# A change to a kernel

A Trainium2 kernel in raw Bass. Each change is traced through the code before it is run; then its result is given, and at the end why.

## The inputs

From the reference program:

~~~python
kernel_name = 'mk_gnn_ffn_d2_gnn_r16_6b0e25'
~~~

The reference program's inputs, by name, type and shape:

~~~text
x: float32 [1250, 768]
src: int32 [40000]
dst: int32 [40000]
L0_gnn_W1s: float32 [768, 768]
L0_gnn_b1s: float32 [768]
L0_gnn_W1d: float32 [768, 768]
L0_gnn_b1d: float32 [768]
L0_gnn_attn1: float32 [8, 96]
L0_gnn_ln1_w: float32 [768]
L0_gnn_ln1_b: float32 [768]
L0_gnn_Wos: float32 [768, 768]
L0_gnn_bos: float32 [768]
L0_gnn_Wod: float32 [768, 768]
L0_gnn_bod: float32 [768]
L0_gnn_attno: float32 [1, 768]
L0_gnn_lno_w: float32 [768]
L0_gnn_lno_b: float32 [768]
L0_ffn_phi: float32 [768, 32, 32]
L0_ffn_scale: float32 [1]
L0_ffn_w1: float32 [32, 768, 192]
L0_ffn_b1: float32 [32, 192]
L0_ffn_w2: float32 [32, 192, 768]
L0_ffn_b2: float32 [32, 768]
L1_gnn_W1: float32 [768, 768]
L1_gnn_b1: float32 [768]
L1_gnn_W2: float32 [768, 768]
L1_gnn_b2: float32 [768]
L1_ffn_router_w: float32 [768, 8]
L1_ffn_router_b: float32 [8]
L1_ffn_w1: float32 [8, 768, 1152]
L1_ffn_b1: float32 [8, 1152]
L1_ffn_w2: float32 [8, 1152, 768]
L1_ffn_b2: float32 [8, 768]
~~~

## The kernel

This version passes the check below. Parts that the changes do not touch are left out, as marked.

~~~python
from contextlib import ExitStack
import concourse.bass as bass
from concourse import mybir
ALU = mybir.AluOpType
ACT = mybir.ActivationFunctionType
AX = mybir.AxisListType
F32 = mybir.dt.float32
I32 = mybir.dt.int32
U32 = mybir.dt.uint32
FR = mybir.dt.float32r
F16, BF16 = mybir.dt.float16, mybir.dt.bfloat16
U16 = mybir.dt.uint16
P = 128
NODES, D = 1250, 768
NB = -(-NODES // P)
ROWS = NB * P
LAST = NODES - (NB - 1) * P
KD = D // P
EDGES = 40000
WIDE, NARROW = 4, P // 4
WIDE_GROUPS = -(-EDGES // (P * WIDE))
WIDE_BLOCKS = -(-NODES // NARROW)
WIDE_VISITS = WIDE_GROUPS + WIDE_BLOCKS - 1
# ... lines 24 to 33 stand in the diff
assert VQ <= P
PAIR_VISITS = -(-EDGES // (2 * P)) + NB - 1
PAIR_RING = 8
# ... lines 37 to 41 left out
HEADS = 8
BANK = 512
ds = bass.ds
# ... lines 45 to 49 left out
class Chain:
    def __init__(self, eng, sem):
        self.eng, self.sem, self.base, self.i, self.per, self.n = eng, sem, 0, None, 0, 0
# ... lines 53 to 59 left out
    def __call__(self, ins):
        ins.then_inc(self.sem, 1)
        self.n += 1
        at = self.base + self.n
        self.eng.wait_ge(self.sem, at if self.i is None else self.i * self.per + at)
        return ins
class Scope(ExitStack):
# ... lines 67 to 74 left out
    def sb(self, name, shape, dt=F32):
        return self.enter_context(self.nc.sbuf_tensor(f"{self.name}_{name}", shape, dt))
    def ps(self, name, shape):
        return self.enter_context(self.nc.psum_tensor(f"{self.name}_{name}", shape, F32))
    def sem(self, name):
        self.sems.append(self.nc.alloc_semaphore(f"{self.name}_{name}"))
        return self.sems[-1]
def head_width(heads):
    he = D // heads + 3
# ... lines 84 to 88 left out
def layer_norms(nc, dve, chain, H, X, W, weight=None, bias=None, row=None, dealt=False, scale=None, st=None):
# ... lines 90 to 96 left out
        last = nc.vector.bn_aggr(W.mv[:, b, :], st[:, b])
# ... lines 98 to 110 left out
    for b in range(NB):
        to, at = H[:, b, :], X[:, b, 0:D]
        if dealt:
            to, at = to.rearrange("p (k q) -> p k q", k=KD), at.rearrange("p (q k) -> p k q", k=KD)
        last = nc.vector.tensor_scalar(to, at, W.mv[:, b, 0:1], W.rstd[:, b:b + 1], ALU.subtract, ALU.mult)
# ... lines 116 to 126 left out
def inverse_roots(nc, dve, chain, W, val, root, out):
    W.n += 1
    dve.sem_inc(W.s_val, 1)
# ... lines 130 to 135 left out
def square_roots(nc, act, W, val, root):
    W.m += 1
    act.wait_ge(W.s_val, W.m)
# ... lines 139 to 145 stand in the diff
        tile_no, unit = c.sb("tile_no", [TQ, 4], I32), c.sb("unit", [TQ, 4], I32)
        tile_nof, unitf = c.sb("tile_nof", [TQ, 4]), c.sb("unitf", [TQ, 4])
        rest, restf = c.sb("rest", [TQ, 4], I32), c.sb("restf", [TQ, 4])
        start = c.sb("start", [TQ, 3, 4])
        steps = c.sb("steps", [P, NEAR_LIST])
        visit_no = c.sb("visit_no", [VQ, VN])
        before = [c.sb(f"before{n}", [TQ, 4, visits], BF16) for n, (_, _, visits) in enumerate(LISTS)]
        ones, onesb = c.sb("ones", [P, P]), c.sb("onesb", [P, P], BF16)
        near_hot, pair_hot = c.sb("near_hot", [TQ, 4, NEAR_LIST]), c.sb("pair_hot", [TQ, 4, PAIR_VISITS, 2])
# ... lines 155 to 159 left out
        blocks = c.sb("blocks", [1, NEAR_VISITS])
# ... lines 161 to 165 left out
        near_u, pair_u = psU[:, 0:NEAR_LIST], psU[:, NEAR_LIST:NEAR_LIST + PAIR_VISITS]
# ... lines 167 to 172 left out
        s_gi, s_id, s_iota, s_cast, s_v = (c.sem(n) for n in ("gi", "ident", "iota", "cast", "v"))
        s_before, s_units, s_hot, s_lists, s_local = (c.sem(n) for n in ("before", "units", "hot", "listed", "local"))
# ... lines 175 to 177 left out
        def _(sp):
            sp.wait_ge(s_zero, 2)
            for j, e, s_e in ((1, dst, s_dst), (0, src, s_src)):
# ... lines 181 to 183 left out
                sp.dma_start(rows[whole:whole + 1, j, 3, 0:full - whole * P], e[3 * TQ * P + whole * P:EDGES].rearrange("(t p) -> t p", t=1)).then_inc(s_e, 16)
            sp.wait_ge(s_zero, 3)
            sp.dma_start(R.X[:, 0:NB - 1, :], x[0:(NB - 1) * P, :].rearrange("(b p) d -> p b d", p=P)).then_inc(s_x, 16)
            sp.dma_start(R.X[0:LAST, NB - 1, :], x[(NB - 1) * P:NODES, :]).then_inc(s_x, 16)
# ... lines 188 to 196 left out
        def _(pool):
# ... lines 198 to 200 left out
            nc.gpsimd.iota(steps[:], [[1, NEAR_LIST]], 0, 0, **lax).then_inc(s_iota, 1)
            nc.gpsimd.iota(visit_no[:], [[VQ, VN]], 0, 1, **lax).then_inc(s_iota, 1)
            nc.gpsimd.iota(R.minus_near[:], [[1, 1]], 0, -1, **lax).then_inc(s_iota, 1)
# ... lines 204 to 208 left out
        def _(dve):
# ... lines 210 to 217 left out
            nc.vector.memset(R.X[:, NB - 1, :], 0.0).then_inc(s_zero, 1)
            dve.wait_ge(s_gi, 1)
# ... lines 220 to 226 stand in the diff
                nc.vector.tensor_single_scalar(unit[:], firsts, bits, ALU.arith_shift_right)
                chain(nc.vector.tensor_single_scalar(rest[:], tile_no[:], tiles - 1, ALU.bitwise_and))
# ... lines 229 to 233 left out
                for q in range(4):
                    last = nc.vector.tensor_scalar(before[n][:, q, :], steps[0:TQ, 0:visits], start[:, n, q:q + 1], None, ALU.is_ge)
# ... lines 236 to 256 left out
                nc.vector.tensor_scalar(R.turn[:, q], pair_tile[0:VQ].rearrange("p v k -> p (v k)"), near_tile[:, q:q + 1], None, ALU.is_equal)
            chain(nc.vector.tensor_tensor(shift[:], near_tile[:], visit_no[:], ALU.subtract))
# ... lines 259 to 264 stand in the diff
            chain(nc.vector.tensor_scalar(down[:], down[:], float(P), None, ALU.mult))
            dve.wait_ge(s_x, 32)
# ... lines 267 to 271 left out
            dve.sem_inc(s_local, 1)
# ... lines 273 to 275 left out
            own = R.ends[:, 0, :, 1:P + 1]
# ... lines 277 to 330 left out
GATHERED = 8
# ... lines 332 to 339 left out
def first_spread(nc, act, R, s_one, s_away, s_spread):
    act.wait_ge(s_one, 1)
    act.wait_ge(R.s_dsts[0], 16)
    nc.scalar.activation(R.away[:, 0], R.dsts[:, 0, :], ACT.Abs, bias=R.minus_near[:]).then_inc(s_away, 1)
    act.wait_ge(s_away, 1)
    nc.scalar.activation(R.spread[:, 0].rearrange("p k e -> p (k e)"), R.away[:, 0], ACT.Relu, scale=-1.0, bias=R.one[:]).then_inc(s_spread, 1)
def project(nc, R, name, weights, table, biases, attn, heads):
    hd, he = D // heads, head_width(heads)
    width = heads * he
    with Scope(nc, name) as c:
        w = [c.sb("w0", [P, KD, D]), R.X[:, 0:KD, :]]
        bias = [c.sb(f"bias{j}", [P, D]) for j in range(2)]
        spare = R.L[:].rearrange("p h n -> p (h n)")
# ... lines 353 to 364 stand in the diff
        def _(sp):
            for j in range(2):
# ... lines 367 to 373 left out
            for s in range(2):
                sp.dma_start(R.dsts[:, s, :], R.near_rows[s * 4:s * 4 + 4, :].rearrange("k p -> (k p)").partition_broadcast(P)).then_inc(R.s_dsts[s], 16)
# ... lines 376 to 393 stand in the diff
                for s in range(2):
                    b = i * 2 + s
                    act.wait_ge(s_turn, b + 1)
                    nc.scalar.copy(rows, blk(R.H, b)).then_inc(s_rows, 1)
                    act.wait_ge(s_turn, b + 2)
                    act.wait_ge(s_mm, b * 4 + 4)
                    nc.scalar.copy(rowsT[s][:].rearrange("p (a k) q -> p a (k q)", a=2), psT[s][:, :, 0:HALF]).then_inc(s_turned, 1)
# ... lines 401 to 408 left out
        def _(dve):
            chain = Chain(dve, s_v)
            dve.sem_inc(s_mm, 8)
            dve.sem_inc(s_taken, 4)
            def byhead(t):
                return t.rearrange("p (h e) -> p h e", h=heads)
            outs = byhead(out[:])
            nc.vector.memset(R.one[:], 1.0).then_inc(s_one, 1)
# ... lines 417 to 425 stand in the diff
            nc.vector.memset(scaled[:, :, hd + 1:hd + 2], 1.0)
            nc.vector.memset(scaled[:, :, hd + 2:hd + 3], -1.0)
# ... lines 428 to 443 stand in the diff
                    dve.wait_ge(s_mm, b * 4 + a + 9)
                    o = outs[:, a * hh:(a + 1) * hh, 0:hd] if heads > 1 else outs[:, :, cut]
# ... lines 446 to 452 stand in the diff
                    dve.wait_ge(s_mm, b * 4 + a + 11)
                    nc.vector.tensor_tensor(dest[:, cut], psO[1][:, a, 0:HALF], bias[1][:, cut], ALU.add).then_inc(s_taken, 1)
                    dve.wait_ge(s_taken, b * 4 + 7 + a)
                    own = dest[:, cut].rearrange("p (h e) -> p h e", h=hh)
                    to, rest = high[:, some, 0:hd], low[:, some, 0:hd]
                    chain(nc.vector.tensor_copy(to, own))
# ... lines 459 to 465 stand in the diff
            def turn(b, s):
                pe.wait_ge(s_rows, b + 1)
                pe.wait_ge(s_turned, b + 1)
                for k in range(KD):
                    last = nc.tensor.transpose(psT[s][:, k // 3, (k % 3) * P:(k % 3 + 1) * P], rows[:, k * P:(k + 1) * P], R.ident[:])
# ... lines 471 to 490 left out
def logits_copied(nc, R, name, fs, heads, begun):
    hd, he = D // heads, head_width(heads)
    width = heads * he
    half = width // 2
    RING = GATHERED
    PAIRS = BATCHES // 2
    with Scope(nc, name) as c:
        at, away, one, spread = R.at, R.away, R.one, R.spread
        g, s_g = gathered(R, width), R.s_near
        dsts, s_d = R.dsts, R.s_dsts
        zr = c.sb("zr", [P, 4, width])
        psZ = [c.ps(f"psZ{k}", [P, 2, BANK]) for k in range(4)]
        s_v, s_away, s_spread, s_copied, s_mm, s_part = (c.sem(x) for x in ("v", "away", "spread", "copied", "mm", "part"))
# ... lines 504 to 506 left out
        def _(sp):
            def load(t, s):
                sp.wait_ge(s_away, t + 1)
                sp.dma_start(dsts[:, s, :], R.near_rows[0:NEAR_VISITS].rearrange("(t k) p -> t (k p)", k=4)[ds(t, 1), :].squeeze(0).partition_broadcast(P)).then_inc(s_d[s], 16)
# ... lines 511 to 515 left out
        def _(act):
            act.sem_inc(s_spread, 3)
            act.sem_inc(s_away, 3)
            act.sem_inc(s_mm, 8)
            def distances(t, s, i):
                act.wait_ge(s_d[s], i * 16 + 16)
                act.wait_ge(s_spread, t + 1)
                nc.scalar.activation(away[:, s], dsts[:, s, :], ACT.Abs, bias=R.minus_near[:]).then_inc(s_away, 1)
            def one_hots(t, s):
                act.wait_ge(s_mm, t * 4 + 4)
                act.wait_ge(s_away, t + 3)
                nc.scalar.activation(spread[:, s].rearrange("p k e -> p (k e)"), away[:, s], ACT.Relu, scale=-1.0, bias=one[:]).then_inc(s_spread, 1)
# ... lines 528 to 534 stand in the diff
                    t = i * 2 + s + 1
                    copy(i * 8 + s * 4, s * 4, i)
                    distances(t, 1 - s, i + s)
                    copy(i * 8 + s * 4 + 1, s * 4 + 1, i)
                    copy(i * 8 + s * 4 + 2, s * 4 + 2, i)
                    one_hots(t, 1 - s)
                    copy(i * 8 + s * 4 + 3, s * 4 + 3, i)
            for j in range(4):
                copy(BATCHES * 4 - 4 + j, j, PAIRS)
        @block.gpsimd
# ... lines 545 to 551 stand in the diff
        @block.vector
# ... lines 553 to 559 stand in the diff
                if heads > 1:
                    for h in range(heads):
                        lo, hi = h * he, (h + 1) * he
                        last = nc.vector.scalar_tensor_tensor(out=zr[:, k, lo:hi], in0=psZ[k][:, lo // half, lo % half:lo % half + he], scalar=0.0, in1=at[:, lo:hi],
                                                              op0=ALU.max, op1=ALU.mult, accum_out=R.L[:, h, ds(n, 1)])
                else:
                    last = nc.vector.scalar_tensor_tensor(out=zr[:, k, :].rearrange("p (a e) -> p a e", a=2), in0=psZ[k][:, :, 0:half], scalar=0.0,
                                                          in1=at[:].rearrange("p (a e) -> p a e", a=2), op0=ALU.max, op1=ALU.mult, accum_out=R.L[:, 0, ds(n, 1)])
# ... lines 568 to 571 left out
            for j in range(4):
                reduce(BATCHES * 4 - 4 + j, j)
            dve.wait_ge(s_part, NEAR_VISITS + 4)
        @block.tensor
        def _(pe):
            def visit(n, j, t):
                k = j % 4
                b = pe.value_load(R.near_block[0:1, ds(n, 1)], min_val=0, max_val=NEAR_BLOCKS - 1)
# ... lines 580 to 591 stand in the diff
                    visit(i * 8 + j, j, i * 2 + j // 4)
            for j in range(4):
                visit(BATCHES * 4 - 4 + j, j, BATCHES - 1)
def edge_softmax(nc, R, name, heads, summed, table=None, width=0):
    W = P + 2
    with Scope(nc, name) as c:
        S = c.sb("S", [VQ, VN, heads, W])
# ... lines 599 to 654 left out
        def _(act):
            act.wait_ge(s_same, 1)
            for q in range(VN):
                nc.scalar.copy(pen[:, 1, q, :, 1:P], bcast(same[:, q], 1, heads)).then_inc(s_pen, 1)
            if summed:
                for b in range(NB):
                    nc.scalar.activation(R.sums[:, b].rearrange("p (c i) -> p c i", c=NB), bcast(R.ident[:], 1, NB), ACT.Copy, scale=0.0).then_inc(s_empty, 1)
            for q in range(VN):
                act.wait_ge(s_exp, q + 1)
                nc.scalar.activation(S[:, q, :, 1:P + 1], S[:, q, :, 1:P + 1], ACT.Exp, scale=-1.0).then_inc(s_exped, 1)
            for h in range(heads):
                act.wait_ge(s_ret, h + 1)
                cols = TILES if summed else NEAR_VISITS
                nc.scalar.copy(R.L[:, h, 0:cols], banks[:, h, 0:cols]).then_inc(s_retd, 1)
        @block.gpsimd
        def _(pool):
            if summed:
                nc.gpsimd.iota(numbers[:], [[1, TILES]], 0, 0, allow_small_or_imprecise_dtypes=True).then_inc(s_numbers, 1)
                pool.wait_ge(s_blank, 1)
                for b in range(NB):
                    nc.gpsimd.tensor_copy(R.counts[:, b, b * P:(b + 1) * P], R.ident[:]).then_inc(s_empty, 1)
            else:
                nc.gpsimd.memset(strip[:], 0.0).then_inc(s_strip, 1)
                pool.wait_ge(s_strip, 1)
                nc.gpsimd.tensor_copy(strip[:, ROWS - P:ROWS], R.ident[:]).then_inc(s_strip, 1)
# ... lines 680 to 684 left out
        def _(dve):
# ... lines 686 to 701 left out
            dve.sem_inc(s_same, 1)
# ... lines 703 to 715 left out
            for n in range(max(1, VN * heads // 4)):
                dve.wait_ge(s_turn, n + 1)
                to = S[:, n * 4 // heads, n * 4 % heads:n * 4 % heads + 4, 1:P + 1] if heads > 1 else S[:, :, 0, 1:P + 1]
# ... lines 719 to 727 left out
            dve.sem_inc(s_side, 1)
# ... lines 729 to 749 left out
            dve.sem_inc(s_carry, 1)
# ... lines 751 to 755 left out
            for q in it:
# ... lines 757 to 759 left out
                dve.sem_inc(s_exp, 1)
def aggregate(nc, R, name, table, width, heads):
    cols = width + 1
    cuts = [(0, width // 2), (width // 2, cols)]
    he = width // heads
    RING, DEEP, BANKS, OWN = PAIR_RING, 4, 3, 3
# ... lines 766 to 768 left out
    with Scope(nc, name) as c:
# ... lines 770 to 776 left out
        s_mm, s_sel, s_add = c.sem("mm"), c.sem("sel"), c.sem("add")
        block = c.enter_context(nc.Block())
        @block.gpsimd
        def _(pool):
            nc.gpsimd.memset(R.acc[:, OWN:NB], 0.0).then_inc(s_cleared, 1)
            for n in range(RING, 2 * PAIR_VISITS):
                pool.wait_ge(s_mm, n - RING + 1 + 8)
                nc.gpsimd.indirect_dma_start(
                    out=g[:, n % RING, 0:width], out_offset=None, in_=table,
                    in_offset=bass.IndirectOffsetOnAxis(ap=R.pair_src[:, n:n + 1], axis=0)).then_inc(s_g[n % RING], 16)
        @block.vector
        def _(dve):
            chain = Chain(dve, s_v)
            chain(nc.vector.memset(g[:, :, width:cols], 1.0))
            dve.sem_inc(s_mm, 8)
            dve.sem_inc(s_add, 2 * BANKS)
            dve.sem_inc(s_w[0], 2)
            def make(v, u, i):
                j = u % DEEP
                dve.wait_ge(s_mm, v * 2 + 2)
                nc.vector.tensor_tensor(sel[:, j], bcast(R.nodes[:, 0:P], 1, 2), bcast(R.pair_dst[:, ds(v * 2, 2)], 2, P), ALU.is_equal).then_inc(s_sel, 1)
# ... lines 798 to 800 left out
                nc.vector.tensor_tensor(rows, rows, bcast(weights[u % 2], 2, he), ALU.mult).then_inc(s_w[0], 1)
# ... lines 802 to 819 left out
            dve.wait_ge(s_add, (PAIR_VISITS + BANKS) * 2)
        @block.scalar
        def _(act):
            def show(v, j):
                act.wait_ge(s_w[0], v + 1)
                nc.scalar.copy(weights[j % 2], R.L[:, :, ds(v * 2, 1)].squeeze(2)).then_inc(s_weights, 1)
# ... lines 826 to 856 left out
def edge_sums(nc, R, name, table, rows, x, room):
    UP = 2.0 ** 15
    DEEP = 4
    BATCH = NB // 2
    fetches, by_scalar = (2, 1, 2, 2), (1, 1, 1, 0)
    SCALAR = sum(by_scalar)
    with Scope(nc, name) as c:
# ... lines 864 to 872 left out
        s_v, s_nodes, s_cast, s_minus, s_away, s_eq, s_sel, s_pick, s_mm = (
            c.sem(n) for n in ("v", "nodes", "cast", "minus", "away", "eq", "sel", "pick", "mm"))
        s_part, s_add, s_rows, s_x = c.sem("part"), c.sem("add"), c.sem("rows"), c.sem("x")
# ... lines 876 to 896 left out
        def _(act):
# ... lines 898 to 900 left out
            def make(i, j):
# ... lines 902 to 904 left out
                nc.scalar.activation(away[:], nodes[:], ACT.Abs, bias=minus[:, ds(grp * WIDE, 1)]).then_inc(s_away, 1)
# ... lines 906 to 908 left out
            act.sem_inc(s_pick, 1)
# ... lines 910 to 915 left out
        def _(dve):
# ... lines 917 to 920 left out
            dve.sem_inc(s_cast, 1)
            w = R.L[:, 0, 0:TILES]
            high, low = weight[:, :, 0], weight[:, :, 1]
            chain(nc.vector.tensor_scalar(high, w, UP, None, ALU.mult))
            chain(nc.vector.scalar_tensor_tensor(out=low, in0=w, scalar=UP, in1=high, op0=ALU.mult, op1=ALU.subtract))
            dve.sem_inc(s_mm, DEEP)
            dve.sem_inc(s_add, DEEP)
            groups, blocks = ([dve.alloc_register(f"{name}_{what}{j}") for j in range(DEEP)] for what in ("group", "block"))
# ... lines 929 to 931 left out
            def make(v, j):
# ... lines 933 to 935 left out
                own = sel[:, j, :, 2, :]
                nc.vector.tensor_tensor(own, bcast(nodes[:, ds(own_block * NARROW, NARROW)], 1, WIDE), bcast(R.dst[:, ds(grp * WIDE, WIDE)], 2, NARROW), ALU.is_equal).then_inc(s_eq, 1)
# ... lines 938 to 940 left out
                nc.vector.tensor_tensor(sel[:, j, :, 0:2, :], bcast(own, 2, 2), bcast(weight[:, ds(grp * WIDE, WIDE), :], 3, NARROW), ALU.mult).then_inc(s_sel, 1)
            def add(v, j):
                own_block = dve.snap(blocks[j], min_val=0, max_val=WIDE_BLOCKS - 1)
                sums, counts = (t[:, :, ds(own_block * NARROW, NARROW)].rearrange("p (a b) q -> p a b q", a=2) for t in (R.sums, R.counts))
                high, low, edges = (psC[j][:, :, 0:BATCH * 3 * NARROW].rearrange("p a (b k q) -> p a b k q", b=BATCH, k=3)[:, :, :, k, :] for k in range(3))
                dve.wait_ge(s_mm, v + 1 + DEEP)
                dve.wait_ge(s_add, v + DEEP)
                nc.vector.tensor_tensor(sums, sums, low, ALU.add).then_inc(s_part, 1)
                nc.vector.tensor_tensor(counts, counts, edges, ALU.add)
                dve.wait_ge(s_part, v + 1)
                nc.vector.tensor_tensor(sums, sums, high, ALU.add).then_inc(s_add, 1)
# ... lines 952 to 968 left out
            dve.wait_ge(s_add, WIDE_VISITS + DEEP)
        @block.tensor
        def _(pe):
            def multiply(i, j):
# ... lines 973 to 978 left out
                for b in range(NB):
                    to = psC[j][:, b // BATCH, b % BATCH * 3 * NARROW:(b % BATCH + 1) * 3 * NARROW]
                    for k in range(WIDE):
                        own = pick[j][:, k, b * P:(b + 1) * P] if k < WIDE - n else fetched[j][:, k - WIDE + n, b * P:(b + 1) * P]
# ... lines 983 to 989 left out
def finish_project(nc, R, name, heads, acc, weight, bias, weights, table, biases, attn):
    hd, he = D // heads, head_width(heads)
    width = head_width(1)
    AHEAD = 2
    with Scope(nc, name) as c:
        W = Roots(c)
        spare = R.L[:].rearrange("p h n -> p (h n)")
# ... lines 997 to 1000 left out
        w = [c.sb("w0", [P, KD, D]), R.X[:, 0:KD, :]]
# ... lines 1002 to 1014 stand in the diff
        def _(sp):
# ... lines 1016 to 1024 left out
            for s in range(2):
                sp.dma_start(R.dsts[:, s, :], R.near_rows[s * 4:s * 4 + 4, :].rearrange("k p -> (k p)").partition_broadcast(P)).then_inc(R.s_dsts[s], 16)
# ... lines 1027 to 1039 stand in the diff
            def exponential(b):
                act.wait_ge(s_low, b + 1)
# ... lines 1042 to 1049 left out
            def turned(b):
# ... lines 1051 to 1053 left out
                nc.scalar.copy(rowsT[b % 2][:].rearrange("p (a k) q -> p a (k q)", a=2), psT[b % 2][:, :, 0:HALF]).then_inc(s_turned, 1)
# ... lines 1055 to 1075 left out
        def _(dve):
            chain = Chain(dve, s_v)
# ... lines 1078 to 1086 stand in the diff
            by_head = acc[:, :, 0:heads * he].rearrange("p b (h e) -> p b h e", h=heads)
            chain(nc.vector.tensor_scalar(den[:], by_head[:, :, :, hd:hd + 1], 1e-30, None, ALU.max))
            chain(nc.vector.reciprocal(den[:], den[:]))
            def divide(b):
                nc.vector.tensor_tensor(v[b % 2][:].rearrange("p (h e) -> p h e", h=heads), by_head[:, b, :, 0:hd], den[:, b].broadcast_to([P, heads, hd]), ALU.mult).then_inc(s_low, 1)
            def normalise(b):
                y, at_b = v[b % 2][:], slice(b, b + 1)
                dve.wait_ge(s_exp, b + 1)
                chain(nc.vector.scalar_tensor_tensor(out=y, in0=y, scalar=0.0, in1=e, op0=ALU.max, op1=ALU.add))
                dve.sem_inc(s_done, 1)
# ... lines 1097 to 1102 left out
                dve.sem_inc(s_val, 1)
# ... lines 1104 to 1110 left out
                chain(nc.vector.tensor_tensor(t, t, W.val[:, at_b], ALU.mult))
                chain(nc.vector.tensor_scalar(t, t, -0.5, 1.5, ALU.mult, ALU.add))
# ... lines 1113 to 1123 stand in the diff
                    cut = slice(a * HALF, (a + 1) * HALF)
# ... lines 1125 to 1130 stand in the diff
                    cut = slice(a * HALF, (a + 1) * HALF)
                    dve.wait_ge(s_mm, b * 4 + a + 3)
                    nc.vector.tensor_tensor(dest[:, cut], psO[1][:, a, 0:HALF], plus[1][:, cut], ALU.add).then_inc(s_taken, 1)
                    dve.wait_ge(s_taken, b * 4 + 3 + a)
                    chain(nc.vector.tensor_copy(high[:, cut], dest[:, cut]))
# ... lines 1136 to 1142 stand in the diff
                    nc.vector.memset(R.at[:, D + 2:D + 3], -1.0)
                    if width > D + 3:
# ... lines 1145 to 1195 left out
def mix_soft(nc, R, name, rows, store, phi, weight, bias, scale, disp, comb, normed, ph, squares, sums):
    LAG = 5
    MIXED = ((0, HALF), (HALF, D + 4))
    with Scope(nc, name) as c:
# ... lines 1200 to 1203 left out
        val, root, rstd, part = (c.sb(x, [P, NB]) for x in ("val", "root", "rstd", "part"))
# ... lines 1205 to 1215 left out
        s_rows, s_turn, s_turned, s_mm, s_sub, s_exp = (c.sem(x) for x in ("rows", "turn", "turned", "mm", "sub", "exp"))
# ... lines 1217 to 1235 left out
        def _(act):
# ... lines 1237 to 1255 left out
            def turned(b):
# ... lines 1257 to 1259 left out
                nc.scalar.copy(rowsT[b % 2][:].rearrange("p (a k) q -> p a (k q)", a=2), turned_of[b][:, :, 0:HALF]).then_inc(s_turned, 1)
            def exponentials(b):
                act.wait_ge(s_sub, b + 1)
                nc.scalar.activation(comb[b], logits_of[b][:].rearrange("p a (k q) -> p (a k) q", q=P), ACT.Exp, bias=rm[:, b % 2:b % 2 + 1],
                                     accum_out=sums[:, b:b + 1]).then_inc(s_exp, 1)
# ... lines 1265 to 1289 left out
        def _(dve):
# ... lines 1291 to 1302 left out
            def divisors(b):
# ... lines 1304 to 1308 left out
                dve.sem_inc(s_den, 1)
            def finish(b):
# ... lines 1311 to 1317 left out
                dve.sem_inc(s_val, 1)
# ... lines 1319 to 1436 left out
        s_mm, s_copy = c.sem("mm"), c.sem("copy")
# ... lines 1438 to 1457 left out
def soft_experts(nc, R, name, hidden_weights, b1, w2, b2, slotsT, eo, room, h, comb, spare):
    G, SHARED = EXPERTS // 4, P // 2
    with Scope(nc, name) as c:
# ... lines 1461 to 1485 left out
        def _(act):
# ... lines 1487 to 1490 left out
            for g in range(G):
# ... lines 1492 to 1497 left out
                for odd in range(2):
                    half = slice(odd * SHARED, (odd + 1) * SHARED)
                    for rows, m, n in ((slice(0, P), 0, odd), (half, 1, 2)):
                        to, at = (t.rearrange("p (a b q) -> p a b q", a=2, b=2)[:, :, odd, :] for t in (hT[rows, m, :], psT[rows, n, :]))
# ... lines 1502 to 1586 left out
        s_mm, s_add, s_stats, s_v, s_val, s_root, s_high = (c.sem(x) for x in ("mm", "add", "stats", "v", "val", "root", "high"))
# ... lines 1588 to 1635 left out
def gcn_layers(nc, R, name, layers):
    GROUPS = ((0, 7), (7, 9), (9, 10))
    CHUNKS = ((0, 4), (4, 7), (7, 10))
    STRIP = slice(P - 32, P)
    MANY = 2048.0
    with Scope(nc, name) as c:
# ... lines 1642 to 1656 left out
        s_took, s_copied_rows, s_filled, s_mix, s_turned, s_mm, s_taken, s_out, s_high = (
            c.sem(x) for x in ("took", "copied_rows", "filled", "mix", "turned", "mm", "taken", "out", "high"))
# ... lines 1659 to 1662 left out
        s_last, s_last_root, s_row = c.sem("last"), c.sem("last_root"), c.sem("row")
# ... lines 1664 to 1711 left out
        def _(dve):
# ... lines 1713 to 1783 left out
            for g, (lo, hi) in enumerate(((0, BANK), (BANK, 2 * BANK), (2 * BANK, ROWS))):
                dve.wait_ge(s_took, g + 1)
                own = counts[STRIP, NB - 1, lo:hi]
# ... lines 1787 to 1893 left out
ME, MHID, TOP = 8, 1152, 2
SIDE = P // 2
# ... lines 1896 to 1901 left out
PAIRED = NB * TOP
# ... lines 1903 to 1912 left out
        rows = self.w1[ds(e, 1)].squeeze(0).rearrange("(k p) h -> p k h", p=P)[:, q * n:(q + 1) * n, :]
# ... lines 1914 to 1916 left out
        rows = self.w2[ds(e, 1)].squeeze(0).rearrange("(k p) d -> p k d", p=P)[:, q * n:(q + 1) * n, :]
# ... lines 1918 to 1920 left out
def route(nc, R, name, wr, br, rows_table, out, weights):
    with Scope(nc, name) as c:
        w, bias = c.sb("w", [P, KD, ME]), c.sb("bias", [ME, 1])
        restT, lg = c.sb("restT", [P, KD, ROWS - 2 * BANK]), c.sb("lg", [ME, ROWS])
        cols = [weights.first[1][:, :, 0:BANK], weights.first[1][:, :, BANK:2 * BANK], restT[:]]
        pr, best = c.sb("probs", [P, NB, ME]), c.sb("best", [P, NB, ME])
        which, whichf = c.sb("which", [P, NB, ME], U32), c.sb("whichf", [P, NB, TOP])
# ... lines 1928 to 1932 left out
        blocks, blocksi = c.sb("blocks", [P, ME]), c.sb("blocksi", [P, ME], I32)
# ... lines 1934 to 1950 left out
        s_w, s_v, s_c, s_turn, s_turned, s_mm = (c.sem(x) for x in ("weights", "v", "consts", "turn", "turned", "mm"))
# ... lines 1952 to 1987 left out
        def _(dve):
            chain = Chain(dve, s_v)
            def turned(b):
                dve.wait_ge(s_turn, b + 1)
                to = cols[b // 4][:, :, b % 4 * P:(b % 4 + 1) * P]
# ... lines 1993 to 2077 left out
            for n in range(0, PAIRED, PAIRED // 4):
                part = slice(n, n + PAIRED // 4)
# ... lines 2080 to 2082 left out
            for s in range(2):
                part = slice(s * SIDE, (s + 1) * SIDE)
# ... lines 2085 to 2128 left out
def experts(nc, R, name, rows_table, weights, b2, out):
    THIRD = MHID // PARTS
    with Scope(nc, name) as c:
        w1t, w2t, s_w1, s_w2 = weights.first, weights.second, weights.s_first, weights.s_second
        b1t, s_b1 = weights.bias, weights.s_bias
        rows = [R.H[:, s, :] for s in range(2)]
# ... lines 2135 to 2186 left out
        def _(pool):
# ... lines 2188 to 2195 left out
            for i in range(MP):
                pool.wait_ge(s_scaled, i + 1)
                if i:
                    pool.wait_ge(s_put, 32 * i)
                    pool.sem_inc(s_landed, 1)
                for s in range(2):
                    nc.gpsimd.indirect_dma_start(out=out, out_offset=bass.IndirectOffsetOnAxis(ap=R.slots[:, i, 2 + s:3 + s], axis=0), in_=y[i % 2], in_offset=None,
                                                 bounds_check=NODES - 1, oob_is_err=False, compute_op=ALU.add).then_inc(s_put, 16)
# ... lines 2204 to 2209 left out
        def _(act):
            for i in range(MP):
# ... lines 2212 to 2215 left out
                for q in range(PARTS):
                    act.wait_ge(s_cross, i * PARTS + q + 1)
                    n = KH // PARTS
                    nc.scalar.copy(hT[:, q * n:(q + 1) * n, :].rearrange("p k q -> p (k q)"), psT[:, q, 0:n * P]).then_inc(s_crossed, 1)
# ... lines 2220 to 2301 left out
def program(nc, A, out):
    with ExitStack() as ctx:
        def sb(name, shape, dt=F32):
            return ctx.enter_context(nc.sbuf_tensor(name, shape, dt))
        class R:
            pass
        R.ident = sb("ident", [P, P])
        R.nodes = sb("nodes", [P, P])
        R.X = sb("X", [P, NB, D])
        h_at = -(-nc.sbuf_base // 32) * 32
        R.H = sb("H", [P, NB, D])
        sb("wider", [P, 8 * NB])
        R.dinv = sb("dinv", [P, NB])
        R.st = sb("st", [P, NB, 2, 6])
        R.mv, R.rstd = sb("mv", [P, NB, 2]), sb("rstd", [P, NB])
        R.eye = nc.dram_tensor("eye", (ROWS, ROWS), F16, kind="Internal").ap()
        stored = nc.dram_tensor("stored", (P, NB, ROWS), U16, kind="Internal").ap()
        R.near_rows = nc.dram_tensor("near_rows", (NEAR_LIST, P), BF16, kind="Internal").ap()
        def table(name, width, rows=ROWS):
            return nc.dram_tensor(name, (rows, width), F32, kind="Internal").ap()
        def spreading(n, width):
            room = ExitStack()
            R.at, R.one = room.enter_context(nc.sbuf_tensor(f"attn{n}", [P, width], F32)), room.enter_context(nc.sbuf_tensor(f"one{n}", [P, 1], F32))
            R.away = room.enter_context(nc.sbuf_tensor(f"away{n}", [P, 2, 4 * P], F32))
            R.spread = room.enter_context(nc.sbuf_tensor(f"spread{n}", [P, 2, 4, P], FR))
            return room
        soft = ctx.enter_context(ExitStack())
        with ExitStack() as gat:
            def keep(name, shape, dt=F32):
                return gat.enter_context(nc.sbuf_tensor(name, shape, dt))
# ... lines 2332 to 2335 left out
            pairs_at = -(-(nc.sbuf_base - 2 * 2 * PAIR_VISITS * 4) // 32) * 32
            assert pairs_at + 2 * 4 * P * 2 <= nc.sbuf_base
            R.near_block, R.pair_block = keep("near_block", [1, NEAR_VISITS], I32), keep("pair_block", [1, PAIR_VISITS], I32)
            R.turn = keep("turn", [VQ, VN, 2 * PAIR_VISITS])
            R.minus_near, R.near_tile = keep("minus_near", [P, 1]), keep("near_tile", [VQ, VN])
            keep("rest", [P, (lists_at + 6 * ROWS * 2 - nc.sbuf_base) // 4 + 1])
            assert nc.sbuf_base >= lists_at + 6 * ROWS * 2
            R.src, R.dst = keep("src", [P, TILES], I32), keep("dst", [P, TILES])
# ... lines 2344 to 2350 stand in the diff
            s_nears = [[apart_sems.sem(f"near{n}{j}") for j in range(GATHERED)] for n in range(2)]
            layers = ((1, HEADS, "W1s", "W1d", "b1s", "b1d", "attn1", "ln1_w", "ln1_b"),
                      (2, 1, "Wos", "Wod", "bos", "bod", "attno", "lno_w", "lno_b"))
            for n, heads, ws, wd, bs, bd, at, lw, lb in layers:
                ws, wd, bs, bd, at, lw, lb = (A["L0_gnn_" + x] for x in (ws, wd, bs, bd, at, lw, lb))
                at = at.rearrange("h d -> (h d)")
                width = heads * head_width(heads)
# ... lines 2358 to 2372 stand in the diff
                    aggregate(nc, R, "a1", before, cols, many)
                    R.s_dsts, R.s_near = s_dsts[1], s_nears[1]
                    R.dsts = nc.alloc_sbuf_tensor_at("dsts2", [P, 2, 4 * P], BF16, offset=pairs_at)
                    with spreading(2, width):
                        finish_project(nc, R, "f1", many, R.acc[:], lw, lb, [ws, wd], fs, [bs, bd], at)
                        logits_copied(nc, R, "l2", fs, heads, BEGUN)
            R.counts = soft.enter_context(nc.sbuf_tensor("counts", [P, NB, ROWS], U16, side="right"))
            counts_at = nc.sbuf_top
            slotsT = nc.alloc_sbuf_tensor_at("slotsT", [P, KD, SE], F32, offset=counts_at)
            rows = nc.alloc_sbuf_tensor_at("rows", [P, NB, width], F32, offset=h_at)
            R.sums = soft.enter_context(nc.sbuf_tensor("summed", [P, NB, ROWS], F32, side="right"))
# ... lines 2384 to 2386 left out
        with soft:
            sums = soft.enter_context(nc.sbuf_tensor("sums", [P, NB], F32))
            room = soft.enter_context(nc.sbuf_tensor("room2", [P, NB * SE], F32, side="right"))
# ... lines 2390 to 2408 left out
            R.high = nc.alloc_sbuf_tensor_at("high", [P, NB, D], FR, offset=high_at)
            soft_combine(nc, R, "m4", comb, eo, sums, R.st[:], stored)
        with ExitStack() as gcn:
            R.room = gcn.enter_context(nc.sbuf_tensor("room", [P, NB * ROWS], F32, side="right"))
            R.excess = nc.alloc_sbuf_tensor_at("excess", [P, NB, ROWS], BF16, offset=counts_at)
            gcn.enter_context(nc.sbuf_tensor("high_room", [P, (high_at - nc.sbuf_base) // 4 + NB * D], F32))
            R.low = nc.alloc_sbuf_tensor_at("low", [P, NB, D], FR, offset=h_at)
            gcn_layers(nc, R, "gc", ((A["L1_gnn_W1"], A["L1_gnn_b1"]), (A["L1_gnn_W2"], A["L1_gnn_b2"])))
        R.slots = sb("slots", [P, MP, 4], I32)
        R.block_expert = sb("block_expert", [1, MB], I32)
        R.block_fresh = sb("block_fresh", [1, MB], I32)
# ... lines 2420 to 2443 left out
~~~

## The check

Each version is built for the chip and then run in the instruction-level simulator with its race detector on. The run must end, and the outputs must be finite and agree with the reference within bounds. A version can fail by a data race, a semaphore race, a deadlock, NaN or inf, wrong values, a read of memory that it has not written, or a refusal by the build. The simulator fills memory that was never written with NaN and refuses most reads of bytes that still belong to an earlier tile. The race detector takes semaphore waits and drains, with what follows from them, as order. Queue order serves between TensorE's matmuls and transposes, except in the row-tile case below; on another engine it does not order a compute instruction's write after an earlier compute instruction's read, whatever the distance. It also counts as data races, when nothing orders them, two engines on one PSUM bank and 32-partition quadrant, reads included; two matmuls from different row tiles of one tiling mode into one bank and quadrant; and two Pool instructions in which different Q7 cores both read or both write the same 16 partitions, the cores being counted from each operand's start partition. A wait on an engine's compute instruction covers its earlier compute instructions. Most reads of SBUF or PSUM bytes last written under another tensor's name are refused, padding included.

## Change 1, to the kernel above

~~~diff
--- before.py
+++ after.py
@@ -24,10 +24,11 @@
 FETCHED = 2
 TILES = WIDE_GROUPS * WIDE
 TQ = TILES // 4
-NEAR = P // 2
-NEAR_BLOCKS = -(-NODES // NEAR)
-NEAR_VISITS = -(-EDGES // P) + NEAR_BLOCKS - 1
-BATCHES = NEAR_VISITS // 4
+NEAR = P
+NEAR_BLOCKS = NB
+BATCHES = -(-(-(-EDGES // P) + NEAR_BLOCKS - 1) // 8) * 2 - 1
+BATCHES += 2 * (BATCHES * 4 < -(-EDGES // P) + NEAR_BLOCKS - 1)
+NEAR_VISITS = BATCHES * 4
 VN = 3
 VQ = -(-NEAR_VISITS // VN)
 NEAR_LIST = VN * VQ
@@ -139,7 +140,7 @@
     nc.scalar.activation(root[:], val[:], ACT.Sqrt).then_inc(W.s_root, 1)
 def setup(nc, R, x, src, dst):
     EARLY = 3
-    LISTS = ((1, 6, NEAR_LIST), (2, 7, PAIR_VISITS), (WIDE, 5, WIDE_VISITS))
+    LISTS = ((1, 7, NEAR_LIST), (2, 7, PAIR_VISITS), (WIDE, 5, WIDE_VISITS))
     with Scope(nc, "set") as c:
         rows = c.sb("rows", [TQ, 2, 4, P], I32)
         rowsf = c.sb("rowsf", [TQ, 2, 4, P])
@@ -220,7 +221,6 @@
             nc.vector.tensor_copy(onesb[:], ones[:])
             dve.wait_ge(s_iota, 4)
             chain(nc.vector.tensor_copy(tile_nof[:], tile_no[:]))
-            nc.vector.tensor_scalar(R.minus_near[NEAR:P, :], R.minus_near[NEAR:P, :], float(NEAR), None, ALU.add)
             dve.wait_ge(s_dst, 48)
             firsts = rows[:, 1, :, 0:1].squeeze(2)
             for n, (tiles, bits, visits) in enumerate(LISTS):
@@ -259,6 +259,8 @@
             chain(nc.vector.tensor_scalar(shift[:], shift[:], float(NEAR), None, ALU.mult))
             for u, visits, to in ((near_u, NEAR_VISITS, R.near_block), (pair_u, PAIR_VISITS, R.pair_block), (wide_u, WIDE_VISITS, R.wide_block)):
                 chain(nc.vector.tensor_tensor(blocks[:, 0:visits], steps[0:1, 0:visits], u[0:1, 0:visits], ALU.subtract))
+                if u is near_u:
+                    chain(nc.vector.tensor_scalar(blocks[:, 0:visits], blocks[:, 0:visits], float(NEAR_BLOCKS - 1), None, ALU.min))
                 chain(nc.vector.tensor_copy(to[:], blocks[:, 0:visits]))
             nc.vector.tensor_copy(R.wide_group[:], wide_u[0:1])
             chain(nc.vector.tensor_tensor(down[:], pair_u, steps[:, 0:PAIR_VISITS], ALU.subtract))
@@ -353,12 +355,11 @@
         at, rows, dest = (spare[:, n * D:(n + 1) * D] for n in range(3))
         rowsT = [c.sb(f"rowsT{s}", [P, KD, P]) for s in range(2)]
         out = c.sb("out", [P, width])
-        high_, low_ = (c.sb(x, [P, width], FR) for x in ("high", "low"))
+        junk = c.sb("junk", [P, hd])
         psT = [c.ps(f"psT{s}", [P, 2, BANK]) for s in range(2)]
         psO = [c.ps(f"psO{j}", [P, 2, BANK]) for j in range(2)]
         s_w, s_b, s_v = [c.sem(f"weights{j}") for j in range(2)], c.sem("biases"), c.sem("v")
         s_rows, s_turn, s_turned, s_mm, s_taken, s_out, s_store = (c.sem(x) for x in ("rows", "turn", "turned", "mm", "taken", "out", "store"))
-        s_parts, s_moved, s_free = c.sem("parts"), c.sem("moved"), c.sem("free")
         s_one, s_away, s_spread, s_half = c.sem("one"), c.sem("away"), c.sem("spread"), c.sem("half")
         block = c.enter_context(nc.Block())
         @block.sync
@@ -376,18 +377,10 @@
             for b in range(NB):
                 sp.wait_ge(s_out, b + 1)
                 sp.dma_start(table[b * P:(b + 1) * P, :], out[:]).then_inc(s_store, 16)
-                sp.wait_ge(s_parts, b + 1)
-                for h in range(2):
-                    own, other = slice(h * NEAR, (h + 1) * NEAR), slice((1 - h) * NEAR, (2 - h) * NEAR)
-                    sp.dma_start(R.fd[own, b * 2 + h, :].bitcast(F32), high_[own].bitcast(F32)).then_inc(s_moved, 16)
-                    sp.dma_start(R.fd[other, b * 2 + h, :].bitcast(F32), low_[own].bitcast(F32)).then_inc(s_moved, 16)
-                sp.wait_ge(s_moved, 64 * (b + 1))
-                sp.sem_inc(s_free, 1)
             sp.wait_ge(s_store, 16 * (1 + NB))
         @block.scalar
         def _(act):
             act.sem_inc(s_store, 16)
-            act.sem_inc(s_free, 1)
             act.sem_inc(s_turn, 1)
             act.sem_inc(s_turned, 2)
             with act.Fori(0, NB // 2) as i:
@@ -417,9 +410,9 @@
             nc.vector.memset(outs[:, :, hd:hd + 1], 1.0)
             if he > hd + 3:
                 nc.vector.memset(outs[:, :, hd + 3:he], 0.0)
-            for r in (high_, low_):
-                cols = byhead(r[:].bitcast(F32))
-                nc.vector.memset(cols[:, :, hd:he], 0.0)
+            for part in range(2):
+                cols = R.fd[:, :, part, :].rearrange("p b (h e) -> p b h e", h=heads)
+                nc.vector.memset(cols[:, :, :, hd:he], 0.0)
             dve.wait_ge(s_b, 48)
             scaled = byhead(R.at[:])
             nc.vector.memset(scaled[:, :, hd:hd + 1], 0.0)
@@ -428,16 +421,15 @@
             if he > hd + 3:
                 nc.vector.memset(scaled[:, :, hd + 3:he], 0.0)
             chain(nc.vector.tensor_scalar(scaled[:, :, 0:hd], byhead(at), 0.8, None, ALU.mult))
-            def linear(low, rows, to):
+            def linear(rows, to):
                 for h in range(heads):
-                    last = nc.vector.scalar_tensor_tensor(out=low[:, h, 0:hd].bitcast(F32), in0=rows(h), scalar=0.2, in1=at[:, h * hd:(h + 1) * hd],
+                    last = nc.vector.scalar_tensor_tensor(out=junk[:], in0=rows(h), scalar=0.2, in1=at[:, h * hd:(h + 1) * hd],
                                                           op0=ALU.mult, op1=ALU.mult, accum_out=to(h))
                 return chain(last)
             with dve.Fori(0, NB) as b:
                 chain.loop(b, 4)
                 dve.wait_ge(s_store, b * 16 + 16)
-                dve.wait_ge(s_free, b + 1)
-                high, low = byhead(high_[:]), byhead(low_[:])
+                high, low = (byhead(R.fd[:, ds(b, 1), part, :].squeeze(1)) for part in range(2))
                 hh = max(1, heads // 2)
                 for a in range(2):
                     cut = slice(a * HALF, (a + 1) * HALF)
@@ -446,7 +438,7 @@
                     p, q = (t.rearrange("p (h e) -> p h e", h=hh) for t in (psO[0][:, a, 0:HALF], bias[0][:, cut]))
                     nc.vector.tensor_tensor(o, p, q, ALU.add).then_inc(s_taken, 1)
                 dve.wait_ge(s_taken, b * 4 + 6)
-                linear(low, lambda h: outs[:, h, 0:hd], lambda h: outs[:, h, hd + 1:hd + 2])
+                linear(lambda h: outs[:, h, 0:hd], lambda h: outs[:, h, hd + 1:hd + 2])
                 nc.vector.tensor_scalar(outs[:, :, hd + 2:hd + 3], outs[:, :, hd + 1:hd + 2], -1.0, None, ALU.mult).then_inc(s_out, 1)
                 for a in range(2):
                     cut, some = slice(a * HALF, (a + 1) * HALF), slice(a * hh, (a + 1) * hh)
@@ -459,7 +451,6 @@
                     lasts = nc.vector.tensor_tensor(rest, own, to.bitcast(F32), ALU.subtract)
                     if a == 0:
                         chain(lasts)
-                lasts.then_inc(s_parts, 1)
             chain.end(NB)
         @block.tensor
         def _(pe):
@@ -528,7 +519,7 @@
             def copy(n, j, i):
                 act.wait_ge(s_g[j], i * 16 + 16)
                 act.wait_ge(s_part, n + 1)
-                nc.scalar.copy(psZ[j % 4][:, 1, 0:half], g[:, j, half:width]).then_inc(s_copied, 1)
+                nc.scalar.copy(psZ[j % 4][:, :, 0:half], g[:, j, :].rearrange("p (a e) -> p a e", a=2)).then_inc(s_copied, 1)
             act.wait_ge(s_begun, 1)
             with act.Fori(0, PAIRS) as i:
                 for s in range(2):
@@ -545,7 +536,7 @@
         def _(pool):
             first_gathers(nc, R, fs, width, begun, RING)
             for n in range(RING, NEAR_VISITS):
-                pool.wait_ge(s_mm, n - RING + 9)
+                pool.wait_ge(s_copied, n - RING + 1)
                 nc.gpsimd.indirect_dma_start(
                     out=g[:, n % RING, :], out_offset=None, in_=fs,
                     in_offset=bass.IndirectOffsetOnAxis(ap=R.near_src[:, n:n + 1], axis=0)).then_inc(s_g[n % RING], 16)
@@ -553,7 +544,8 @@
         def _(dve):
             chain = Chain(dve, s_v)
             dve.sem_inc(s_part, 4)
-            chain(nc.vector.memset(R.L[:, :, NEAR_VISITS:NEAR_LIST], 0.0))
+            if NEAR_LIST > NEAR_VISITS:
+                chain(nc.vector.memset(R.L[:, :, NEAR_VISITS:NEAR_LIST], 0.0))
             def reduce(n, j):
                 k = j % 4
                 dve.wait_ge(s_mm, n + 9)
@@ -580,12 +572,14 @@
                 if k == 0:
                     pe.wait_ge(s_spread, t + 3)
                 pe.wait_ge(s_copied, n + 1)
-                rows = R.fd[:, ds(b, 1), :].squeeze(1)
-                nc.tensor.matmul(psZ[k][:, 0, 0:half], spread[:, j // 4, k, :], rows[:, 0:half], start=True, stop=True)
-                nc.tensor.matmul(psZ[k][:, 1, 0:half], spread[:, j // 4, k, :], rows[:, half:width], start=False, stop=True, skip_group_check=True)
-                nc.tensor.matmul(psZ[k][:, 0, 0:half], R.ident[:], g[:, j, 0:half], start=False, stop=True, skip_group_check=True).then_inc(s_mm, 1)
+                for a in range(2):
+                    for part in range(2):
+                        last = nc.tensor.matmul(psZ[k][:, a, 0:half], spread[:, j // 4, k, :], R.fd[:, ds(b, 1), part, a * half:(a + 1) * half].squeeze(1),
+                                                start=False, stop=True, skip_group_check=True)
+                last.then_inc(s_mm, 1)
             for k in range(4):
-                last = nc.tensor.matmul(psZ[k][:, 1, 0:half], spread[:, 0, k, :], R.fd[:, 0, half:width], start=True, stop=True)
+                for a in range(2):
+                    last = nc.tensor.matmul(psZ[k][:, a, 0:half], spread[:, 0, k, :], R.fd[:, 0, 0, a * half:(a + 1) * half], start=True, stop=True)
             last.then_inc(s_begun, 1)
             with pe.Fori(0, PAIRS) as i:
                 for j in range(8):
@@ -1002,13 +996,12 @@
         plus, at = [R.X[:, KD + j, :] for j in range(2)], R.X[:, KD + 2, :]
         rowsT = [c.sb(f"rowsT{s}", [P, KD, P]) for s in range(2)]
         out = c.sb("out", [P, width])
-        high, low = (c.sb(x, [P, width], FR) for x in ("high", "low"))
+        junk = c.sb("junk", [P, D])
         psT = [c.ps(f"psT{s}", [P, 2, BANK]) for s in range(2)]
         psO = [c.ps(f"psO{j}", [P, 2, BANK]) for j in range(2)]
         s_ln, s_w, s_b, s_v = c.sem("norm"), [c.sem(f"weights{j}") for j in range(2)], c.sem("biases"), c.sem("v")
         s_low, s_exp, s_side, s_done, s_val, s_root, s_normed = (c.sem(x) for x in ("low", "exp", "side", "done", "variance", "rooted", "normed"))
         s_turn, s_turned, s_mm, s_taken, s_out, s_store = (c.sem(x) for x in ("turn", "turned", "mm", "taken", "out", "store"))
-        s_parts, s_moved, s_free = c.sem("parts"), c.sem("moved"), c.sem("free")
         s_one, s_away, s_spread = c.sem("one"), c.sem("away"), c.sem("spread")
         block = c.enter_context(nc.Block())
         @block.sync
@@ -1027,13 +1020,6 @@
             for b in range(NB):
                 sp.wait_ge(s_out, b + 1)
                 sp.dma_start(table[b * P:(b + 1) * P, :], out[:]).then_inc(s_store, 16)
-                sp.wait_ge(s_parts, b + 1)
-                for h in range(2):
-                    own, other = slice(h * NEAR, (h + 1) * NEAR), slice((1 - h) * NEAR, (2 - h) * NEAR)
-                    sp.dma_start(R.fd[own, b * 2 + h, :].bitcast(F32), high[own].bitcast(F32)).then_inc(s_moved, 16)
-                    sp.dma_start(R.fd[other, b * 2 + h, :].bitcast(F32), low[own].bitcast(F32)).then_inc(s_moved, 16)
-                sp.wait_ge(s_moved, 64 * (b + 1))
-                sp.sem_inc(s_free, 1)
             sp.wait_ge(s_store, 16 * NB)
         @block.scalar
         def _(act):
@@ -1078,9 +1064,6 @@
             nc.vector.memset(out[:, D:D + 1], 1.0)
             if width > D + 3:
                 nc.vector.memset(out[:, D + 3:width], 0.0)
-            for r in (high, low):
-                cols = r[:].bitcast(F32)
-                nc.vector.memset(cols[:, D:width], 0.0)
             nc.vector.memset(R.one[:], 1.0).then_inc(s_one, 1)
             degree, inverse = c_degree[:], R.dinv[:]
             chain(nc.vector.tensor_scalar(degree, acc[:, :, heads * he:heads * he + 1].squeeze(2), 1.0, None, ALU.add))
@@ -1113,11 +1096,10 @@
                 chain(nc.vector.tensor_tensor(inv, inv, t, ALU.mult))
                 nc.vector.scalar_tensor_tensor(out=R.H[:, b, :], in0=R.H[:, b, :], scalar=inv, in1=bs[:], op0=ALU.mult, op1=ALU.add).then_inc(s_normed, 1)
             def linear(at_rows, to):
-                return chain(nc.vector.scalar_tensor_tensor(out=low[:, 0:D].bitcast(F32), in0=at_rows, scalar=0.2, in1=at, op0=ALU.mult, op1=ALU.mult, accum_out=to))
+                return chain(nc.vector.scalar_tensor_tensor(out=junk[:], in0=at_rows, scalar=0.2, in1=at, op0=ALU.mult, op1=ALU.mult, accum_out=to))
             def project(b):
                 if b:
                     dve.wait_ge(s_store, b * 16)
-                    dve.wait_ge(s_free, b)
                 else:
                     dve.wait_ge(s_b, 48)
                 for a in range(2):
@@ -1125,6 +1107,8 @@
                     dve.wait_ge(s_mm, b * 4 + a + 1)
                     nc.vector.tensor_tensor(out[:, cut], psO[0][:, a, 0:HALF], plus[0][:, cut], ALU.add).then_inc(s_taken, 1)
                 dve.wait_ge(s_taken, b * 4 + 2)
+                high, low = (R.fd[:, b, part, :] for part in range(2))
+                nc.vector.memset(R.fd[:, b, :, D:width], 0.0)
                 linear(out[:, 0:D], out[:, D + 1:D + 2])
                 nc.vector.tensor_scalar(out[:, D + 2:D + 3], out[:, D + 1:D + 2], -1.0, None, ALU.mult).then_inc(s_out, 1)
                 for a in range(2):
@@ -1136,7 +1120,6 @@
                     lasts = nc.vector.tensor_tensor(low[:, cut], dest[:, cut], high[:, cut].bitcast(F32), ALU.subtract)
                     if a == 0:
                         chain(lasts)
-                lasts.then_inc(s_parts, 1)
                 if b == 0:
                     nc.vector.memset(R.at[:, D:D + 1], 0.0)
                     nc.vector.memset(R.at[:, D + 1:D + 2], 1.0)
@@ -2344,7 +2327,7 @@
             R.wide_src = keep("wide_src", [P, FETCHED, WIDE_VISITS], I32)
             R.wide_group, R.wide_block = keep("wide_group", [1, WIDE_VISITS], I32), keep("wide_block", [1, WIDE_VISITS], I32)
             setup(nc, R, A["x"], A["src"], A["dst"])
-            R.L = gat.enter_context(nc.sbuf_tensor("L", [P, HEADS, NEAR_LIST], F32))
+            R.L = gat.enter_context(nc.sbuf_tensor("L", [P, HEADS, max(NEAR_LIST, 2 * PAIR_VISITS)], F32))
             apart_sems = gat.enter_context(Scope(nc, "gt"))
             s_dsts = [[apart_sems.sem(f"dsts{n}{s}") for s in range(2)] for n in range(2)]
             R.s_fetched = [apart_sems.sem(f"fetched{j}") for j in range(PAIR_RING)]
@@ -2358,15 +2341,15 @@
                 fs = table(f"fs{n}", width)
                 if n == 1:
                     R.s_dsts, R.s_near = s_dsts[0], s_nears[0]
-                    with nc.sbuf_tensor("fd1", [P, NEAR_BLOCKS, width], FR) as R.fd, nc.sbuf_tensor("dsts1", [P, 2, 4 * P], BF16) as R.dsts, spreading(1, width):
+                    with nc.sbuf_tensor("fd1", [P, NEAR_BLOCKS, 2, width], FR) as R.fd, nc.sbuf_tensor("dsts1", [P, 2, 4 * P], BF16) as R.dsts, spreading(1, width):
                         project(nc, R, "p1", [ws, wd], fs, [bs, bd], at, heads)
                         logits_copied(nc, R, "l1", fs, heads, BEGUN)
                     R.fetched = R.X[:, 0:LENT, :].rearrange("p b d -> p (b d)")[:, 0:PAIR_RING * (width + 1)].rearrange("p (n d) -> p n d", n=PAIR_RING)
                     edge_softmax(nc, R, "s1", heads, False, fs, width)
                     first = fs, width, heads, lw, lb
                     continue
-                with nc.sbuf_tensor("fd2", [P, NEAR_BLOCKS * width + 16], FR) as fd:
-                    R.fd = fd[:, 0:NEAR_BLOCKS * width].rearrange("p (n e) -> p n e", e=width)
+                with nc.sbuf_tensor("fd2", [P, NEAR_BLOCKS * 2 * width + 16], FR) as fd:
+                    R.fd = fd[:, 0:NEAR_BLOCKS * 2 * width].rearrange("p (n k e) -> p n k e", k=2, e=width)
                     before, cols, many, lw, lb = first
                     acc_at = (nc.sbuf_base - NB * (cols + 1) * 4) // 32 * 32
                     R.acc = nc.alloc_sbuf_tensor_at("acc1", [P, NB, cols + 1], F32, offset=acc_at)
~~~

### Trace

1. Diff in order.
- Constants: NEAR, NEAR_BLOCKS, BATCHES, NEAR_VISITS; LISTS bits 6 to 7.
- setup: the minus_near add leaves; a clamp on `blocks` enters.
- project: `high_`, `low_` become `junk` [P, hd]; s_parts, s_moved, s_free and the SP moves leave; fd tails are cleared; `linear` writes junk; high/low are views of R.fd.
- logits_copied: copy seeds both psZ banks; Pool waits on s_copied; the memset becomes conditional; four matmuls per visit; the preamble opens both banks.
- finish_project: the same move into R.fd, junk [P, D], a tail memset per block.
- program: width of L, shapes of fd1 and fd2.

2. Constants. ceil(40000/128) = 313 and NB = 10. 313 + 9 = 322; ceil(322/8) = 41, so BATCHES = 81, and 324 ≥ 322 adds nothing. NEAR_VISITS = 324, PAIRS = 40, VQ = 108, NEAR_LIST = 324. The loop serves visits 0..319 and the tail 320..323, with BATCHES odd as before (83). PAIR_VISITS = 157 + 9 = 166, so L needs 332 columns and gets max(324, 332) = 332; TILES = 316 fits. near_u and pair_u end at column 490, within 512. The memset of an empty range is guarded.

3. Do the two surplus visits index past the tables? Block = step - tile; with tile 312, visits 322 and 323 would give 10 and 11. The clamp makes them 9, within `max_val=NEAR_BLOCKS - 1`. The clamp reads and writes `blocks` between two chained instructions and is chained itself. If the tile is 312, shift is (312 - 322) * 128 = -1280, so the local numbers of its edges are negative and match no partition; how softmax masks them is in left-out lines. Any use of NEAR there is unseen too.

4. minus_near. The iota gives -p. Formerly partitions 64 and up repeated the lower numbers so that K = 128 held high and low together. Now 128 nodes have their own partitions and the two parts have two matmuls. Removing the add matches. Local numbers are bf16: integers to 256 are exact, and larger ones cannot round below 128.

5. PSUM in logits. `nc.scalar.copy(psZ[j % 4][:, :, 0:half], ...)` writes a seed, then four `start=False` matmuls add. Are the written-bits set? The Trainium skill's PSUM page says engine writes leave the bits alone and a matmul sets those of its columns. The preamble runs `start=True` over columns 0:half of both banks with 128 output partitions, so all bits are set. Its operands spread slot 0 and `R.fd[:, 0, 0, ...]` were written in project. ACT starts after s_begun, on the last of eight matmuls. Half is about 400, below 512. Each part adds once; the seed is fp32 and complete, so the identity matmul is not missed.

6. Order there. Copy n waits s_part ≥ n + 1 with base 4: reduce n - 4 is done. PE waits s_copied ≥ n + 1. DVE waits s_mm ≥ n + 9 with base 8. The banks of one k are never shared at one time. The increment sits on the fourth matmul, and matmuls complete in order.

7. Gather ring. Visit n = 8 refills slot 0 after s_copied ≥ 1, the end of copy 0; n = 323 waits for 316, copy 315, which read slot 3. PE no longer reads g. Closed by `pool.wait_ge(s_copied, n - RING + 1)`.

8. Removed s_free in project. The last subtraction of a trip, `lasts` at a = 1, reads dest and R.fd without a wait of its own. The next trip writes outs, then chains in `linear`; that wait covers earlier DVE work before dest is written. `out` is guarded by s_store. The fd block changes with b, so its reuse needs nothing. The number of chain calls per trip stays the same, so `chain.loop(b, 4)` still fits.

9. `linear` in project, heads = 8. The loop issues
`scalar_tensor_tensor(out=junk[:], in0=rows(h), ..., accum_out=to(h))`
for h = 0..7 and only then `return chain(last)`. Formerly the output was `low[:, h, 0:hd]`, eight disjoint ranges. Now all eight write the same bytes of junk, hd = 96 floats per partition. Is there a wait between h = 0 and h = 1? None is in the loop: no then_inc and no wait_ge. The accumulator column differs per head, which does not help junk.

10. Does queue order serve for those writes? The check takes waits and drains as order and grants queue order to TensorE. The Vector page's DRAIN section calls the pipeline flush a start-to-start gap and not a visibility fence. Two DVE writes to the same bytes with no wait or explicit drain between them are therefore unordered. It bears out that logits' discarded output is `zr[:, k, lo:hi]`, with separate ranges per head and four slots. Nobody reads junk, so values are unharmed, yet the overlap of writes stands, on every schedule, in the first trip of project "p1".

11. finish_project `linear`. One instruction per call, chained, so junk there is ordered.

12. fd2 against acc1. Taking width 772 and cols 801 as rough sizes, fd[b] spans b * 6176 to (b + 1) * 6176, and acc starts near 29.8 KB with 3208 bytes per block. fd[8] ends at 55584, before acc[9] at about 58.6 KB; so project(b) touches acc blocks up to b only. Divide(b) reads acc[b], increments s_low; ACT follows and DVE waits s_exp before project(b) writes. The addresses equal those of the earlier b * 2 + h layout. Columns 0:D of both parts and D:width are all rewritten as fd2 before logits reads them.

13. Operands. The tail memsets now address float32r directly where the code before used `.bitcast(F32)`. The Trainium skill does not say whether a memset may have that dtype, so a refusal remains possible but is not shown. Space: fd sizes are unchanged and project loses two width-long buffers for 384 bytes.

14. Weighing. The arithmetic of lists, seeding, ring and aliasing holds as far as printed. The one fault followed to its end is the repeated unwaited write of junk by eight Vector instructions in project's `linear`. A build refusal of the float32r memset would come earlier but rests on an unknown. The forecast is a data race on junk, met in the first project block.

Verdict before the run: it fails with a data race (chance of passing: 27 in 100).

### Result

The version was refused by the build.

~~~text
AssertionError: memset: ap has dtype dt.float32r, which MEMSET cannot write (the compiler back end fails NEFF generation with NCC_IXCG864, an ISA check); memset a float32 bitcast of the access pattern instead, ap.bitcast(dt.float32), which fills it with the constant's float32 bits (a float32r matmul truncates the low 12 mantissa bits of whatever the tile holds)
  line 2424, in kernel: program(nc, args, out)
  line 2345, in program: project(nc, R, "p1", [ws, wd], fs, [bs, bd], at, heads)
  line 401, in project: @block.vector
  line 415, in _: nc.vector.memset(cols[:, :, :, hd:he], 0.0)
~~~

## Trying a fix

Step 13 left the dtype open; the message settles it: MEMSET cannot write float32r. Line 415 is project's `nc.vector.memset(cols[:, :, :, hd:he], 0.0)`. There `cols` became a view of the FR tensor R.fd, and the old `.bitcast(F32)` was lost. finish_project's `nc.vector.memset(R.fd[:, b, :, D:width], 0.0)` has the same slip. Both need a float32 view.

Two later faults are mended too. Steps 9 and 10 name the unwaited overlap on junk; each head gets its own range. The change also separates two equal counts: NEAR_VISITS falls from 332 to 324, while 2 * PAIR_VISITS stays 332. The `cols` of edge_softmax therefore returns 324 weights per head, yet aggregate's `show` reads 332 columns of R.L. The copy must span 2 * PAIR_VISITS.

~~~diff
--- before.py
+++ after.py
@@ -356,5 +356,5 @@
         rowsT = [c.sb(f"rowsT{s}", [P, KD, P]) for s in range(2)]
         out = c.sb("out", [P, width])
-        junk = c.sb("junk", [P, hd])
+        junk = c.sb("junk", [P, D])
         psT = [c.ps(f"psT{s}", [P, 2, BANK]) for s in range(2)]
         psO = [c.ps(f"psO{j}", [P, 2, BANK]) for j in range(2)]
@@ -413,5 +413,5 @@
             for part in range(2):
                 cols = R.fd[:, :, part, :].rearrange("p b (h e) -> p b h e", h=heads)
-                nc.vector.memset(cols[:, :, :, hd:he], 0.0)
+                nc.vector.memset(cols[:, :, :, hd:he].bitcast(F32), 0.0)
             dve.wait_ge(s_b, 48)
             scaled = byhead(R.at[:])
@@ -424,5 +424,5 @@
             def linear(rows, to):
                 for h in range(heads):
-                    last = nc.vector.scalar_tensor_tensor(out=junk[:], in0=rows(h), scalar=0.2, in1=at[:, h * hd:(h + 1) * hd],
+                    last = nc.vector.scalar_tensor_tensor(out=junk[:, h * hd:(h + 1) * hd], in0=rows(h), scalar=0.2, in1=at[:, h * hd:(h + 1) * hd],
                                                           op0=ALU.mult, op1=ALU.mult, accum_out=to(h))
                 return chain(last)
@@ -659,5 +659,5 @@
             for h in range(heads):
                 act.wait_ge(s_ret, h + 1)
-                cols = TILES if summed else NEAR_VISITS
+                cols = TILES if summed else 2 * PAIR_VISITS
                 nc.scalar.copy(R.L[:, h, 0:cols], banks[:, h, 0:cols]).then_inc(s_retd, 1)
         @block.gpsimd
@@ -1109,5 +1109,5 @@
                 dve.wait_ge(s_taken, b * 4 + 2)
                 high, low = (R.fd[:, b, part, :] for part in range(2))
-                nc.vector.memset(R.fd[:, b, :, D:width], 0.0)
+                nc.vector.memset(R.fd[:, b, :, D:width].bitcast(F32), 0.0)
                 linear(out[:, 0:D], out[:, D + 1:D + 2])
                 nc.vector.tensor_scalar(out[:, D + 2:D + 3], out[:, D + 1:D + 2], -1.0, None, ALU.mult).then_inc(s_out, 1)
~~~

Both memsets now write float32 views of the same bytes, so this refusal goes. Junk grows to 3072 bytes per partition, less than the two width-long buffers that left. The copy of 332 columns matches its former span and fits L, but it needs banks filled that far; the left-out matmul likely takes the full width of R.turn. The surplus visits' masking and other uses of NEAR in left-out lines remain the main risk. A pass is somewhat likelier than not. Chance of passing: 55 in 100.

The patched version passed the check.

The run confirms that the float32 views lift the refusal and that the patched version passes; it was not run on a chip. The patch cures the fault and gives up no part of the change.

The try calls the overlap on junk and the short copy "Two later faults". No run tested either repair alone, so neither is proven. The sentence that `show` reads 332 columns goes beyond the printed line, which reads the single column `v * 2` for each `v` and so only even columns; what reads the odd ones is left out. How far the banks are filled was a guess at left-out lines, as the forecast's "likely" admits.

## Why change 1 failed

The rule that decides the case is the builder's: a memset may not write a float32r access pattern. A view made by slicing and `rearrange` keeps the dtype of its tensor, and `fd1` is allocated as `FR`. The removed code cleared its `FR` tiles through `r[:].bitcast(F32)`, and that cast protected the passing kernel. The value is zero, so nothing is lost to the truncation that the message mentions.

On a chip. The build refuses this version, so no program exists and nothing reaches a chip.

The trace in hindsight. Step 13 found the place, "address float32r directly where the code before used `.bitcast(F32)`", then left it as an unknown, and step 14 ranked it below the junk race. The removed memset blocks, both with the cast, pointed to a builder rule, and a refusal precedes any race.

The junk overlap of steps 9 and 10 was not run, and a race there is only likely: the printed check denies queue order for a write after a read and does not name two writes. The patched version does not have the overlap, since each head has its own range.

Step 2 checked only the width of L, not the copy `cols = TILES if summed else NEAR_VISITS` that fills it. Columns 324 to 331 miss the copied weights there, a likely second fault that no run showed. Step 14's claim that the arithmetic of lists holds as far as printed is therefore too strong: the copy and its reader `R.L[:, :, ds(v * 2, 1)]` are both printed.

To carry over. When a memset moves to a float32r tile, check that its operand is still bitcast to float32. When a visit count changes, recheck each copy that used it as the length of another list.
